# A change to a kernel

A Trainium2 kernel in Tile. Each change is traced through the code before it is run; then its result is given, and at the end why.

## The kernel

This version passes the check below.

~~~python
from contextlib import ExitStack
import concourse.bass as bass
import concourse.tile as tile
from concourse import mybir
from concourse.bass import ds, ts
from concourse.masks import make_identity
from concourse._compat import with_exitstack
FP = mybir.dt.float32
I32 = mybir.dt.int32
AF = mybir.ActivationFunctionType
ALU = mybir.AluOpType
AX = mybir.AxisListType
P = 128
TB = 512
NT = TB // P
SL = 256
EPS = 1e-5
FEW = 5
LAG = 5
ENG = mybir.EngineType
IN_ORDER = {ENG.PE, ENG.DVE, ENG.Activation, ENG.SP}
SYNC = mybir.DependencyInfo(mybir.DependencyClass.Sync, mybir.DependencyReason.DATA)
GROUPS = (12, 4)
@with_exitstack
def kernel_body(
    ctx: ExitStack,
    tc: tile.TileContext,
    x: bass.AP,
    decay: bass.AP,
    wqT: bass.AP,
    wvT: bass.AP,
    wgT: bass.AP,
    woT: bass.AP,
    ln_g: bass.AP,
    ln_b: bass.AP,
    gate_w: bass.AP,
    w1: bass.AP,
    b1: bass.AP,
    w2: bass.AP,
    b2: bass.AP,
    out: bass.AP,
):
    nc = tc.nc
    B, L, D = x.shape
    H = decay.shape[0]
    E, _, F = w1.shape
    NC = D // P
    NF = F // P
    NB = B * L // TB
    BPS = L // TB
    DH = D // H
    assert sum(GROUPS) == NB
    xb = x.rearrange("b (n t p) d -> (b n) p t d", t=NT, p=P)
    ob = out.rearrange("b (n t p) d -> (b n) p t d", t=NT, p=P)
    const = ctx.enter_context(tc.tile_pool(name="const", bufs=1))
    ctx.enter_context(tc.manual_schedule(engines=IN_ORDER))
    work = ctx.enter_context(tc.tile_pool(name="work", bufs=2))
    small = ctx.enter_context(tc.tile_pool(name="small", bufs=2))
    slot = ctx.enter_context(tc.tile_pool(name="slot", bufs=2))
    ROW = D + 8
    KEPT = NC * F + D + NF + 1
    dram = ctx.enter_context(tc.tile_pool(name="dram", bufs=1, space=bass.MemoryType.DRAM))
    ps_a = ctx.enter_context(tc.tile_pool(name="ps_a", bufs=3, space=bass.MemoryType.PSUM))
    ps_y = ctx.enter_context(tc.tile_pool(name="ps_y", bufs=2, space=bass.MemoryType.PSUM))
    ps_s = ctx.enter_context(tc.tile_pool(name="ps_s", bufs=3, space=bass.MemoryType.PSUM))
    lam_col = const.tile([P, NC], FP, tag="lam_col", name="lam_col")
    x_tiles = {}
    WIDE = 5
    wide_done = []
    def wide_tile(name):
        wide_done.append(False)
        t = work.tile([P, NT, D], FP, tag="x", name=name, bufs=WIDE)
        return t, len(wide_done) - 1
    def wide_is_free():
        return wide_done[-WIDE]
    def load_x(i):
        t, k = wide_tile(f"x_{i}")
        nc.sync.dma_start(out=t, in_=xb[i])
        x_tiles[i] = t, k
    def load_square(name, w):
        t = const.tile([P, NC, D], FP, tag=name, name=name)
        nc.sync.dma_start(out=t, in_=w.rearrange("(c p) o -> p c o", p=P))
        return t
    load_x(0)
    lam_row = const.tile([1, H], FP, tag="lam_row", name="lam_row")
    nc.sync.dma_start(out=lam_row, in_=decay[:, 1, :].rearrange("h x -> x h"))
    wv_sb = load_square("wv_sb", wvT)
    wg_sb = load_square("wg_sb", wgT)
    wq_sb = load_square("wq_sb", wqT)
    lng_sb = const.tile([P, NC], FP, tag="lng", name="lng_sb")
    nc.sync.dma_start(out=lng_sb, in_=ln_g)
    lnb_sb = const.tile([P, NC], FP, tag="lnb", name="lnb_sb")
    nc.sync.dma_start(out=lnb_sb, in_=ln_b)
    wo_sb = load_square("wo_sb", woT)
    gw_sb = const.tile([P, NC, E], FP, tag="gw", name="gw_sb")
    nc.sync.dma_start(out=gw_sb, in_=gate_w.rearrange("(c p) e -> p c e", p=P))
    ident = const.tile([P, P], FP, tag="ident", name="ident")
    make_identity(nc, ident)
    ones = const.tile([P, P], FP, tag="ones", name="ones")
    nc.vector.memset(ones, 1.0)
    tri = const.tile([P, P], FP, tag="tri", name="tri")
    nc.gpsimd.memset(tri, 0.0)
    nc.gpsimd.affine_select(
        out=tri, in_=tri, compare_op=ALU.is_gt, fill=-1.0, base=0,
        pattern=[[1, P]], channel_multiplier=-1,
    )
    lam_ch = const.tile([1, H, DH], FP, tag="lam_ch", name="lam_ch")
    nc.vector.tensor_copy(lam_ch, lam_row.unsqueeze(2).broadcast_to([1, H, DH]))
    eps_sb = const.tile([P, 1], FP, tag="eps", name="eps_sb")
    nc.vector.memset(eps_sb, EPS)
    half_neg = const.tile([P, NT, 1], FP, tag="half_neg", name="half_neg")
    nc.vector.memset(half_neg, -0.5)
    rank_sb = const.tile([P, NT, E], FP, tag="rank", name="rank_sb")
    for e in range(E):
        nc.vector.memset(rank_sb[:, :, e : e + 1], float(E - e))
    within = const.tile([P, E, NT + 1], FP, tag="within", name="within")
    nc.vector.memset(within, 1.0)
    nc.vector.memset(within[:, :, 0:1], 0.0)
    takes = []
    for k in range(2):
        takes.append(const.tile([P, E, NT + 1], FP, tag=f"take_{k}", name=f"take_{k}"))
        nc.vector.memset(takes[k][:, :, NT:], 0.0)
    load_x(1)
    load_x(2)
    kept = const.tile([P, E, KEPT], FP, tag="kept", name="kept")
    w2_sb = const.tile([P, E, NF, D], FP, tag="w2_sb", name="w2_sb")
    for e in range(E):
        nc.vector.memset(kept[:, e, KEPT - 1 :], float(E - e))
    def keep(e, after):
        dma = nc.sync.dma_start(
            out=w2_sb[:, e, :, :], in_=w2[e].rearrange("(c p) d -> p c d", p=P)
        )
        if after is not None:
            tc.add_manual_dep(dma.ins, after, SYNC, reason="not all at once")
        at = 0
        for src, n in (
            (w1[e].rearrange("(c p) f -> p c f", p=P), NC),
            (b2[e : e + 1].partition_broadcast(P), 1),
            (b1[:, ts(e, NF)].unsqueeze(1), 1),
        ):
            size = n * src.shape[-1]
            nc.sync.dma_start(
                out=kept[:, e, at : at + size].rearrange("p (c f) -> p c f", c=n), in_=src
            )
            at += size
    MAXS = 21
    m_tab = const.tile([1, MAXS, E], FP, tag="m_tab", name="m_tab")
    nc.gpsimd.iota(m_tab, [[1, MAXS], [0, E]], base=0, channel_multiplier=0,
                   allow_small_or_imprecise_dtypes=True)
    row_tab = const.tile([1, 2, MAXS, E], FP, tag="row_tab", name="row_tab")
    nc.gpsimd.iota(row_tab[:, 1], [[0, MAXS], [1, E]], base=0, channel_multiplier=0,
                   allow_small_or_imprecise_dtypes=True)
    m_rows = const.tile([1, 4, E], FP, tag="m_rows", name="m_rows")
    nc.vector.tensor_scalar_mul(m_rows, m_tab[:, :4, :], float(SL))
    NONE = 2 * TB * max(GROUPS)
    zeros = const.tile([P, 1, D], FP, tag="zeros", name="zeros")
    nc.gpsimd.memset(zeros, 0.0)
    none = const.tile([P, 2 * E - 1, ROW - D], FP, tag="none", name="none")
    nc.gpsimd.iota(none, [[P, 2 * E - 1], [0, ROW - D]], base=NONE, channel_multiplier=1,
                   allow_small_or_imprecise_dtypes=True)
    nc.gpsimd.memset(none[:, :, 1:2], 0.0)
    def put_none(rows, k, n):
        rows = rows.rearrange("(n p) d -> p n d", p=P)
        return (
            nc.gpsimd.dma_start(out=rows[:, :, :D], in_=zeros.broadcast_to([P, n, D])),
            nc.gpsimd.dma_start(out=rows[:, :, D:], in_=none[:, k : k + n, :]),
        )
    no_rows = dram.tile([E * P, ROW], FP, tag="no_rows", name="no_rows")
    number = const.tile([P, NT, ROW - D], FP, tag="number", name="number")
    nc.gpsimd.iota(number, [[2 * P, NT], [0, ROW - D]], base=0, channel_multiplier=2,
                   allow_small_or_imprecise_dtypes=True)
    class Group:
        def __init__(self, k, n_blocks):
            self.k, self.n_blocks = k, n_blocks
            self.full = max(0, 4 * n_blocks - 7)
            self.rest = 8 * n_blocks + 7 - 2 * self.full
            assert self.rest <= MAXS
            self.cap = n_blocks * TB + P
            self.dump = E * self.cap
            rows = self.dump + (E - 1) * P
            self.xs = dram.tile([rows, ROW], FP, tag=f"xs_{k}", name=f"xs_{k}")
            self.ys = dram.tile(
                [NONE + (2 * E - 1) * P, D], FP, tag=f"ys_{k}", name=f"ys_{k}"
            )
            self.first = const.tile([P, E], FP, tag=f"first_{k}", name=f"first_{k}")
            nc.gpsimd.iota(self.first, [[self.cap, E]], base=0, channel_multiplier=0,
                           allow_small_or_imprecise_dtypes=True)
            self.base = self.first
            self.taken = const.tile([1, E], FP, tag=f"taken_{k}", name=f"taken_{k}")
            nc.vector.memset(self.taken, 0.0)
            self.filled = []
            self.stored = []
            self.dumps = const.tile([1, MAXS, 1], FP, tag=f"dumps_{k}", name=f"dumps_{k}")
            nc.vector.tensor_scalar(
                self.dumps, m_tab[:, :, 0:1], float(E - 1 - self.rest), 0.0, ALU.add, ALU.max
            )
            nc.vector.tensor_scalar(
                self.dumps, self.dumps, float(P), float(self.dump), ALU.mult, ALU.add
            )
            self.off = const.tile([1, MAXS, E], FP, tag=f"off_{k}", name=f"off_{k}")
            nc.vector.scalar_tensor_tensor(
                self.off, m_tab, float(P), self.dumps.broadcast_to([1, MAXS, E]),
                ALU.mult, ALU.subtract,
            )
        def put(self, dma, filled=None):
            key = f"xs_{self.k}"
            tc.declare_no_dep(dma.ins, group=key, reason="rows of their own")
            tc.add_to_no_dep_group(key, dma.ins)
            (self.filled if filled is None else filled).append(dma.ins.name)
        def put_none(self, row, e):
            self.put(nc.gpsimd.dma_start(out=self.xs[ds(row, P), :], in_=no_rows[ts(e, P), :]))
        def get(self, dma, writers):
            tc.add_to_no_dep_group(f"xs_{self.k}", dma.ins)
            for name in writers:
                tc.add_manual_dep(dma.ins, name, SYNC, reason="rows written before")
        def store(self, dma):
            key = f"ys_{self.k}"
            tc.declare_no_dep(dma.ins, group=key, reason="rows of their own")
            tc.add_to_no_dep_group(key, dma.ins)
            self.stored.append(dma.ins.name)
    groups = [Group(k, n) for k, n in enumerate(GROUPS)]
    def put_nones(after):
        for dma in put_none(no_rows, 0, E):
            tc.add_manual_dep(dma.ins, after, SYNC, reason="weights come first")
        for gr in groups:
            for dma in put_none(gr.xs[gr.dump :, :], E, E - 1):
                tc.add_manual_dep(dma.ins, after, SYNC, reason="weights come first")
                gr.put(dma)
    place = {}
    for gr in groups:
        for j in range(gr.n_blocks):
            place[len(place)] = (gr, j)
    def rstd_of(var, name, last=False):
        n = var.shape[1]
        r = small.tile([P, n, 1], FP, tag="rstd", name=f"rstd_{name}", bufs=6)
        if last:
            nc.scalar.activation(r, var, AF.Sqrt, bias=eps_sb)
            nc.vector.reciprocal(r, r)
            return r
        nc.vector.tensor_scalar_add(r, var, EPS)
        nc.gpsimd.tensor_tensor(r, r, half_neg[:, :n, :], ALU.pow)
        return r
    def row_stats(src, name):
        mv = small.tile([P, NT, 2], FP, tag="mv", name=f"mv_{name}")
        for t in range(NT):
            st = small.tile([P, 6], FP, tag="bnst", name=f"bnst_{name}_{t}", bufs=4)
            nc.vector.bn_stats(st, src(t))
            nc.vector.bn_aggr(mv[:, t, :], st)
        return mv
    def normalise(dst, src, mv, r, name):
        less = small.tile([P, 2, 1], FP, tag="less2", name=f"less_{name}")
        nc.vector.scalar_tensor_tensor(
            less, mv[:, 2:, 0:1], -1.0, r[:, 2:, :], ALU.mult, ALU.mult
        )
        for t in range(2):
            nc.vector.tensor_scalar(
                dst[:, t, :], src(t), mv[:, t, 0:1], r[:, t, :], ALU.subtract, ALU.mult
            )
        for t in range(2, NT):
            nc.scalar.activation(
                dst[:, t, :], src(t), AF.Identity, bias=less[:, t - 2, :], scale=r[:, t, :]
            )
    def columns_of(src, dst, name):
        for c in range(NC):
            pt = ps_a.tile([P, TB], FP, tag="pa", name=f"pt_{name}_{c}")
            for t in range(NT):
                nc.tensor.transpose(pt[:, ts(t, P)], src[:, t, ts(c, P)], ident)
            nc.scalar.copy(dst[:, c, :], pt)
    def project(w, xT, o, name):
        ps = ps_a.tile([P, TB], FP, tag="pa", name=name)
        for c in range(NC):
            last = nc.tensor.matmul(
                ps, w[:, c, ts(o, P)], xT[:, c, :], start=(c == 0), stop=(c == NC - 1)
            )
        projected[0] = last.ins.name
        return ps
    projected = [None]
    states = {}
    x1s = {}
    slots = []
    def attention(i):
        x_t, x_k = x_tiles.pop(i)
        xT = work.tile([P, NC, TB], FP, tag="xT", name=f"xT_{i}", bufs=1)
        columns_of(x_t, xT, f"x_{i}")
        yield
        state = work.tile([P, NC, TB], FP, tag="state", name=f"state_{i}")
        for o in range(NC):
            v_ps = project(wv_sb, xT, o, f"v_{i}_{o}")
            first = i % BPS == 0
            nc.vector.tensor_tensor_scan(
                state[:, o, :],
                lam_col[:, o : o + 1].broadcast_to([P, TB]),
                v_ps,
                0.0 if first else states[i - 1][:, o, TB - 1 : TB],
                ALU.mult,
                ALU.add,
            )
        states[i] = state
        yield
        gate = work.tile([P, NC, TB], FP, tag="gate", name=f"gate_{i}")
        for o in range(NC):
            g_ps = project(wg_sb, xT, o, f"g_{i}_{o}")
            nc.scalar.activation(gate[:, o, :], g_ps, AF.Tanh, scale=0.5)
            nc.vector.scalar_tensor_tensor(
                gate[:, o, :], gate[:, o, :], 1.0, g_ps, ALU.add, ALU.mult
            )
        yield
        y = work.tile([P, NC, TB], FP, tag="y", name=f"y_{i}", bufs=1)
        for o in range(NC):
            q_ps = project(wq_sb, xT, o, f"q_{i}_{o}")
            nc.vector.tensor_tensor(y[:, o, :], q_ps, state[:, o, :], ALU.mult)
        yield
        yn = work.tile([P, NT, D], FP, tag="y", name=f"yn_{i}", bufs=1)
        yt = []
        for t2 in range(NT // 2):
            pt = ps_y.tile([P, 2, D], FP, tag="py", name=f"yt_{i}_{t2}")
            for u in range(2):
                for c in range(NC):
                    nc.tensor.transpose(
                        pt[:, u, ts(c, P)], y[:, c, ts(2 * t2 + u, P)], ident
                    )
            yt.append(pt)
        mv = row_stats(lambda t: yt[t // 2][:, t % 2, :], f"y{i}")
        r = rstd_of(mv[:, :, 1:2], f"y{i}")
        yield
        normalise(yn, lambda t: yt[t // 2][:, t % 2, :], mv, r, f"y{i}")
        yield
        yg = work.tile([P, NC, TB], FP, tag="yg", name=f"yg_{i}", bufs=1)
        for c in range(NC):
            pt = ps_a.tile([P, TB], FP, tag="pa", name=f"yc_{i}_{c}")
            for t in range(NT):
                nc.tensor.transpose(pt[:, ts(t, P)], yn[:, t, ts(c, P)], ident)
            nc.scalar.activation(
                yg[:, c, :], pt, AF.Identity,
                bias=lnb_sb[:, c : c + 1], scale=lng_sb[:, c : c + 1],
            )
            nc.vector.tensor_tensor(yg[:, c, :], yg[:, c, :], gate[:, c, :], ALU.mult)
        yield
        rr = work.tile([P, NT, ROW], FP, tag="x1", name=f"x1_{i}", bufs=3)
        nc.vector.tensor_scalar_add(rr[:, :, D:], number, float(2 * TB * place[i][1]))
        for t2 in range(NT // 2):
            o_ps = ps_a.tile([P, 2, D], FP, tag="pa", name=f"ao_{i}_{t2}")
            for u in range(2):
                for c in range(NC):
                    nc.tensor.matmul(
                        o_ps[:, u, :], yg[:, c, ts(2 * t2 + u, P)], wo_sb[:, c, :],
                        start=(c == 0), stop=(c == NC - 1),
                    )
            nc.vector.tensor_tensor(
                rr[:, 2 * t2 : 2 * t2 + 2, :D], o_ps, x_t[:, 2 * t2 : 2 * t2 + 2, :], ALU.add
            )
        wide_done[x_k] = True
        x1 = rr
        mv = row_stats(lambda t: rr[:, t, :D], f"a{i}")
        r = rstd_of(mv[:, :, 1:2], f"a{i}")
        yield
        normalise(x1[:, :, :D], lambda t: rr[:, t, :D], mv, r, f"a{i}")
        x1s[i] = x1
        yield
        x1T = work.tile([P, NC, TB], FP, tag="x1T", name=f"x1T_{i}", bufs=1)
        columns_of(x1, x1T, f"x1_{i}")
        yield
        lg_ps = ps_y.tile([P, NT, E], FP, tag="py", name=f"lg_{i}")
        for t in range(NT):
            for c in range(NC):
                nc.tensor.matmul(
                    lg_ps[:, t, :], x1T[:, c, ts(t, P)], gw_sb[:, c, :],
                    start=(c == 0), stop=(c == NC - 1),
                )
        def stat(name):
            return small.tile([P, NT, 1], FP, tag=name, name=f"{name}_{i}")
        def row(name):
            return small.tile([P, NT, E], FP, tag=name, name=f"{name}_{i}")
        def wide(s):
            return s.broadcast_to([P, NT, E])
        m = stat("m")
        nc.vector.tensor_reduce(m, lg_ps, AX.X, ALU.max)
        less = small.tile([P, NT, E + 1], FP, tag="less_lg", name=f"less_lg_{i}")
        nc.vector.tensor_tensor(less[:, :, :E], lg_ps, wide(m), ALU.subtract)
        hot = small.tile([P, 2, NT, E], FP, tag="hot", name=f"hot_{i}")
        eq = row("eq")
        nc.vector.scalar_tensor_tensor(
            eq, less[:, :, :E], 0.0, rank_sb, ALU.is_equal, ALU.mult
        )
        first = x1[:, :, D + 1 : D + 2]
        nc.vector.tensor_reduce(first, eq, AX.X, ALU.max)
        nc.vector.tensor_tensor(hot[:, 0], eq, wide(first), ALU.is_equal)
        rest = row("rest")
        nc.vector.scalar_tensor_tensor(
            rest, hot[:, 0], -3.0e38, less[:, :, :E], ALU.mult, ALU.add
        )
        nc.vector.tensor_reduce(less[:, :, E:], rest, AX.X, ALU.max)
        g = small.tile([P, NT, E + 1], FP, tag="g", name=f"g_{i}")
        nc.scalar.activation(g, less, AF.Exp)
        eq2 = row("eq2")
        nc.vector.tensor_tensor(eq2, rest, wide(less[:, :, E:]), ALU.is_equal)
        nc.vector.tensor_tensor(eq2, eq2, rank_sb, ALU.mult)
        best = stat("best")
        nc.vector.tensor_reduce(best, eq2, AX.X, ALU.max)
        nc.vector.tensor_tensor(hot[:, 1], eq2, wide(best), ALU.is_equal)
        gr, j = place[i]
        taken = takes[i % 2]
        nc.vector.tensor_tensor(
            taken[:, :, :NT].rearrange("p e t -> p t e"), hot[:, 0], hot[:, 1], ALU.add
        )
        upto = small.tile([P, E * (NT + 1)], FP, tag="upto", name=f"upto_{i}")
        nc.vector.tensor_tensor_scan(
            upto, within.rearrange("p e t -> p (e t)"), taken.rearrange("p e t -> p (e t)"),
            0.0, ALU.mult, ALU.add,
        )
        den = stat("den")
        nc.vector.tensor_reduce(den, g[:, :, :E], AX.X, ALU.add)
        nc.vector.scalar_tensor_tensor(den, den, 1e-8, g[:, :, E:], ALU.mult, ALU.add)
        nc.vector.tensor_scalar_add(den, den, 1.0)
        nc.vector.reciprocal(den, den)
        second = x1[:, :, D + 3 : D + 4]
        nc.vector.tensor_tensor(second, g[:, :, E:], den, ALU.mult)
        nc.vector.tensor_tensor(x1[:, :, D + 2 : D + 3], den, second, ALU.subtract)
        yield
        n_ps = ps_y.tile([P, E, NT + 1], FP, tag="py", name=f"n_{i}")
        nc.tensor.matmul(n_ps, ones, upto, start=True, stop=False)
        nc.tensor.matmul(
            n_ps, tri, taken.rearrange("p e t -> p (e t)"), start=False, stop=True
        )
        at = row("at")
        nc.vector.tensor_tensor(
            at, n_ps[:, :, :NT].rearrange("p e t -> p t e"),
            gr.base.unsqueeze(1).broadcast_to([P, NT, E]), ALU.add,
        )
        base = small.tile([P, E], FP, tag=f"base", name=f"base_{i}")
        nc.vector.tensor_tensor(base, n_ps[:, :, NT], gr.base, ALU.add)
        gr.base = base
        nc.vector.tensor_tensor(
            hot, hot, at.unsqueeze(1).broadcast_to([P, 2, NT, E]), ALU.mult
        )
        pos = small.tile([P, 2, NT, 1], I32, tag="pos", name=f"pos_{i}", bufs=3)
        with nc.allow_low_precision(reason="row numbers are whole and below 2 ** 24"):
            nc.vector.tensor_reduce(
                pos.rearrange("p k t o -> p (k t) o"), hot.rearrange("p k t e -> p (k t) e"),
                AX.X, ALU.add,
            )
        filled = gr.filled
        def scatter(t):
            for k in range(2):
                dma = nc.gpsimd.indirect_dma_start(
                    out=gr.xs,
                    out_offset=bass.IndirectOffsetOnAxis(ap=pos[:, k, t, :], axis=0),
                    in_=x1s[i][:, t, :],
                    in_offset=None,
                )
                gr.put(dma, filled)
                if paced[0] is not None:
                    tc.add_manual_dep(dma.ins, paced[0], SYNC, reason="not all at once")
        to_scatter.extend((scatter, t, filled) for t in range(NT))
        schedule(gr, j)
        if i < FEW or j == gr.n_blocks - 1:
            scatter_all()
        yield
    to_scatter = []
    paced = [None]
    def scatter_some():
        if to_scatter:
            scatter, t, _ = to_scatter.pop(0)
            scatter(t)
    def scatter_all():
        paced[0] = None
        while to_scatter:
            scatter_some()
    def schedule(gr, j):
        n = max(0, 4 * (j + 1) - 7) - max(0, 4 * j - 7)
        plan_slots(gr, f"{gr.k}_{j}", n, False)
        if j == gr.n_blocks - 1:
            ends = small.tile([1, E], I32, tag="s_ends", name=f"ends_{gr.k}")
            nc.vector.tensor_copy(ends, gr.base[:1, :])
            for e in range(E):
                row = nc.values_load(
                    ends[:, e : e + 1], engines=[ENG.Pool],
                    min_val=e * gr.cap, max_val=(e + 1) * gr.cap - P,
                )
                gr.put_none(row, e)
            plan_slots(gr, f"{gr.k}_rest", gr.rest, True)
    def plan_slots(gr, name, n, rest):
        if n == 0:
            return
        size = P if rest else SL
        def vec(tag, dtype=FP):
            return small.tile([1, E], dtype, tag=f"s_{tag}", name=f"{tag}_{name}")
        def tab(tag):
            return small.tile([1, MAXS, E], FP, tag=f"s_{tag}", name=f"{tag}_{name}")[:, :n, :]
        def wide(v):
            return v.unsqueeze(1).broadcast_to([1, n, E])
        gone = vec("gone")
        nc.vector.scalar_tensor_tensor(
            gone, gr.taken, float(P), gr.first[:1, :], ALU.mult, ALU.add
        )
        rows = vec("rows", I32)
        nc.vector.scalar_tensor_tensor(
            rows, gr.base[:1, :], float(size - 1 if rest else 0), gone, ALU.add, ALU.subtract
        )
        full = vec("full", I32)
        nc.vector.tensor_single_scalar(
            full, rows, size.bit_length() - 1, ALU.logical_shift_right
        )
        upto = vec("upto")
        nc.vector.tensor_tensor_scan(upto, ones[:1, :E], full, 0.0, ALU.mult, ALU.add)
        below = vec("below")
        nc.vector.tensor_tensor(below, upto, full, ALU.subtract)
        got = tab("got")
        nc.vector.tensor_tensor(got, wide(below), m_tab[:, :n, :], ALU.is_le)
        past = tab("past")
        nc.vector.tensor_tensor(past, wide(upto), m_tab[:, :n, :], ALU.is_le)
        nc.vector.tensor_tensor(got, got, past, ALU.subtract)
        row = vec("row")
        nc.vector.scalar_tensor_tensor(row, below, -float(size), gone, ALU.mult, ALU.add)
        if not rest:
            took = vec("take")
            nc.vector.tensor_reduce(took, got.rearrange("x m e -> x e m"), AX.X, ALU.add)
            nc.vector.scalar_tensor_tensor(
                gr.taken, took, float(size // P), gr.taken, ALU.mult, ALU.add
            )
        off = gr.off if rest else m_rows
        nc.vector.tensor_tensor(row_tab[:, 0, :n, :], wide(row), off[:, :n, :], ALU.add)
        both = small.tile([1, 2, MAXS, E], FP, tag="s_both", name=f"both_{name}", bufs=1)[:, :, :n, :]
        nc.vector.tensor_tensor(
            both, row_tab[:, :, :n, :], got.unsqueeze(1).broadcast_to([1, 2, n, E]), ALU.mult
        )
        plan = small.tile([1, 2, MAXS, 1], I32, tag="s_plan", name=f"plan_{name}", bufs=5)
        with nc.allow_low_precision(reason="row and expert numbers"):
            nc.vector.tensor_reduce(plan[:, :, :n, :], both, AX.X, ALU.add)
        if rest:
            nc.vector.tensor_tensor(
                plan[:, 0, :n, :], plan[:, 0, :n, :], gr.dumps[:, :n, :], ALU.add
            )
        for m in range(n):
            slots.append((gr, f"{name}_{m}", plan, m, size, gr.filled))
        gr.filled = []
    def load_slot(s):
        gr, name, plan, m, size, writers = s
        row = nc.values_load(
            plan[0:1, 0, m, :], engines=[ENG.SP],
            min_val=0, max_val=gr.dump + (E - 1) * P - size,
        )
        xg = slot.tile([P, SL // P, ROW], FP, tag="xg", name=f"xg_{name}", bufs=4)
        xg = xg[:, : size // P, :]
        gr.get(
            nc.sync.dma_start(
                out=xg, in_=gr.xs[ds(row, size), :].rearrange("(p t) d -> p t d", p=P),
            ),
            writers,
        )
        return gr, name, plan, m, size, xg
    def slot_weights(s):
        gr, name, plan, m, size, xg = s
        e = nc.values_load(
            plan[0:1, 1, m, :], engines=[ENG.Activation], min_val=0, max_val=E - 1
        )
        w1_t = slot.tile([P, 1, NC * F], FP, tag="w1", name=f"w1_{name}", bufs=3)
        nc.scalar.copy(w1_t, kept[:, ds(e, 1), : NC * F])
        wb = slot.tile([P, 1, KEPT - NC * F], FP, tag="wb", name=f"wb_{name}", bufs=4)
        nc.scalar.copy(wb, kept[:, ds(e, 1), NC * F :])
        w1_t = w1_t[:, 0, :].rearrange("p (c f) -> p c f", c=NC)
        return gr, name, plan, m, size, xg, w1_t, wb[:, 0, :]
    def slot_columns(s):
        gr, name, plan, m, size, xg, w1_t, wb = s
        xgT = slot.tile([P, NC, SL], FP, tag="xgT", name=f"xgT_{name}")[:, :, :size]
        pt = ps_s.tile([P, NC, SL], FP, tag="ps", name=f"xt_{name}")[:, :, :size]
        for c in range(NC):
            for t in range(size // P):
                nc.tensor.transpose(pt[:, c, ts(t, P)], xg[:, t, ts(c, P)], ident)
        nc.scalar.copy(xgT, pt)
        return gr, name, plan, m, size, xg, xgT, w1_t, wb
    def slot_first(s):
        gr, name, plan, m, size, xg, xgT, w1_t, wb = s
        b1_t = wb[:, D : D + NF]
        hT = slot.tile([P, NF, SL], FP, tag="hT", name=f"hT_{name}")[:, :, :size]
        per = TB // size
        for f0 in range(0, NF, per):
            ph = ps_s.tile([P, per, size], FP, tag="ps", name=f"ph_{name}_{f0}")
            for u in range(per):
                for c in range(NC):
                    nc.tensor.matmul(
                        ph[:, u, :], w1_t[:, c, ts(f0 + u, P)], xgT[:, c, :],
                        start=(c == 0), stop=(c == NC - 1),
                    )
            for u in range(per):
                f = f0 + u
                nc.scalar.activation(
                    hT[:, f, :], ph[:, u, :], AF.Relu, bias=b1_t[:, f : f + 1]
                )
        return gr, name, plan, m, size, xg, hT, wb
    def slot_second(s):
        gr, name, plan, m, size, xg, hT, wb = s
        n_t = size // P
        b2_t = wb[:, :D].unsqueeze(1)
        e = nc.values_load(plan[0:1, 1, m, :], engines=[ENG.PE], min_val=0, max_val=E - 1)
        y = slot.tile([P, SL // P, D], FP, tag="ysl", name=f"ysl_{name}", bufs=4)[:, :n_t, :]
        po = ps_s.tile([P, SL // P, D], FP, tag="ps", name=f"po_{name}")[:, :n_t, :]
        for t in range(n_t):
            for f in range(NF):
                nc.tensor.matmul(
                    po[:, t, :], hT[:, f, ts(t, P)], w2_sb[:, ds(e, 1), f, :],
                    start=(f == 0), stop=(f == NF - 1),
                )
        weight = slot.tile([P, SL // P, 1], FP, tag="weight", name=f"weight_{name}")[:, :n_t, :]
        to = slot.tile([P, SL // P, 1], I32, tag="to", name=f"to_{name}", bufs=4)[:, :n_t, :]
        mine = wb[:, D + NF :]
        nc.vector.scalar_tensor_tensor(
            to, xg[:, :, D + 1 : D + 2], mine, xg[:, :, D : D + 1], ALU.is_equal, ALU.add
        )
        nc.vector.scalar_tensor_tensor(
            weight, xg[:, :, D + 1 : D + 2], mine, xg[:, :, D + 2 : D + 3],
            ALU.is_equal, ALU.mult,
        )
        nc.vector.tensor_tensor(weight, weight, xg[:, :, D + 3 : D + 4], ALU.add)
        nc.vector.tensor_tensor(y, po, b2_t.broadcast_to([P, n_t, D]), ALU.add)
        for t in range(n_t):
            last = nc.vector.scalar_tensor_tensor(
                y[:, t, :], y[:, t, :], weight[:, t, :], xg[:, t, :D], ALU.mult, ALU.add
            )
        paced[0] = last.ins.name
        return gr, size, to, y
    def store_slot(s):
        gr, size, to, y = s
        for t in range(size // P):
            gr.store(nc.gpsimd.indirect_dma_start(
                out=gr.ys,
                out_offset=bass.IndirectOffsetOnAxis(ap=to[:, t, :], axis=0),
                in_=y[:, t, :],
                in_offset=None,
            ))
        left[gr.k] -= size // P
        if left[gr.k] == 0:
            to_load.extend((i, h) for i in place if place[i][0] is gr for h in range(HT))
    HT = NT // 2
    def load_sum(i, h):
        gr, j = place[i]
        if wide_is_free():
            y2, k = wide_tile(f"y2_{i}_{h}")
            y2 = y2.rearrange("p (t k) d -> p t k d", k=2)
        else:
            y2, k = work.tile([P, NT, ROW], FP, tag="x1", name=f"y2_{i}_{h}", bufs=3), None
            y2 = y2.rearrange("p t d -> p (t d)")[:, : NT * D]
            y2 = y2.rearrange("p (t k d) -> p t k d", k=2, d=D)
        dma = nc.sync.dma_start(
            out=y2,
            in_=gr.ys[ts(2 * j + h, TB), :].rearrange("(t p k) d -> p t k d", t=HT, p=P),
        )
        for name in gr.stored:
            tc.add_manual_dep(dma.ins, name, SYNC, reason="rows stored before")
        to_weigh.extend((i, h, t, y2, k) for t in range(HT))
        came.extend([clock[0]] * HT)
    def weigh(i, h, t, y2, k):
        if t == 0:
            stats[i, h] = small.tile([P, HT, 2], FP, tag="mvf", name=f"mvf_{i}_{h}", bufs=WIDE + 1)
        z = y2[:, t, 0, :]
        nc.vector.tensor_tensor(z, z, y2[:, t, 1, :], ALU.add)
        st = small.tile([P, 6], FP, tag="bnst", name=f"bnst_f{i}_{h}_{t}", bufs=4)
        nc.vector.bn_stats(st, z)
        nc.vector.bn_aggr(stats[i, h][:, t, :], st)
        if t == HT - 1:
            to_scale.append((i, h, y2, k))
    def scale_of(i, h, y2, k):
        r = rstd_of(stats[i, h][:, :, 1:2], f"f{i}_{h}", not any(left.values()))
        to_less.append((i, h, y2, k, r))
    def less_of(i, h, y2, k, r):
        less = small.tile([P, HT, 1], FP, tag="less", name=f"less_{i}_{h}", bufs=3)
        nc.vector.scalar_tensor_tensor(
            less, stats[i, h][:, :, 0:1], -1.0, r, ALU.mult, ALU.mult
        )
        to_end.append((i, h, y2, k, r, less))
    def end(i, h, y2, k, r, less):
        for t in range(HT):
            z = y2[:, t, 0, :]
            nc.scalar.activation(z, z, AF.Identity, bias=less[:, t, :], scale=r[:, t, :])
        to_write.append((i, h, y2, k))
    def write_out():
        for k in written:
            wide_done[k] = True
        written.clear()
        for i, h, y2, k in to_write:
            nc.sync.dma_start(out=ob[i][:, ts(h, HT), :], in_=y2[:, :, 0, :])
            if k is not None:
                written.append(k)
        to_write.clear()
    loaded, ready, turned, hidden, out_of = [], [], [], [], []
    to_load, to_weigh, to_scale, to_less = [], [], [], []
    to_end, to_write, written = [], [], []
    stats = {}
    left = {gr.k: 2 * gr.full + gr.rest for gr in groups}
    turn = [0]
    clock = [0]
    came = []
    WAY = 4
    debt = [0.0]
    def load_ahead():
        while slots and len(loaded) + len(ready) + len(turned) < 3:
            if any(slots[0][5] is filled for _, _, filled in to_scatter):
                if loaded or ready or turned:
                    break
                scatter_all()
            loaded.append(load_slot(slots.pop(0)))
    def turn_ahead():
        if not turned:
            weights_ahead()
        if ready and not turned:
            turned.append(slot_columns(ready.pop(0)))
    def weights_ahead():
        if loaded and not ready:
            ready.append(slot_weights(loaded.pop(0)))
    def combining():
        return to_load or to_weigh or to_scale or to_less or to_end or to_write
    def some_combining(n):
        write_out()
        while to_end:
            end(*to_end.pop(0))
        parts = list(to_less)
        to_less.clear()
        for k in range(n):
            if to_load and len(to_weigh) <= 2 * HT and wide_is_free():
                load_sum(*to_load.pop(0))
            elif to_weigh and came[0] + WAY <= clock[0]:
                came.pop(0)
                weigh(*to_weigh.pop(0))
            else:
                debt[0] += n - k
                break
        for part in parts:
            less_of(*part)
        while to_scale:
            scale_of(*to_scale.pop(0))
    def half():
        turn[0] ^= 1
        done, size = 0, P
        if turn[0] or not hidden:
            load_ahead()
            turn_ahead()
            if turned:
                size = done = turned[0][4]
                weights_ahead()
                hidden.append(slot_first(turned.pop(0)))
        if not done and (len(hidden) == 2 or (hidden and not turned and not slots)):
            size = done = hidden[0][4]
            out_of.append(slot_second(hidden.pop(0)))
        elif out_of:
            store_slot(out_of.pop(0))
        if done and not turn[0] and to_scatter:
            far = sum(all(s[5] is not filled for _, _, filled in to_scatter) for s in slots)
            for _ in range(-(-len(to_scatter) // (far + 1))):
                scatter_some()
        load_ahead()
        turn_ahead()
        if not any(left.values()):
            return done
        todo = 3 * len(to_load) + len(to_weigh)
        debt[0] += todo * size / (P * max(1, 2 * sum(left.values()) - 8))
        clock[0] += size // P
        due = int(debt[0])
        debt[0] -= due
        some_combining(due)
        return done
    steps = {i: attention(i) for i in range(NB)}
    next(steps[0])
    lam_flat = lam_ch.rearrange("x h d -> x (h d)")
    lam_ps = ps_a.tile([P, TB], FP, tag="pa", name="lam_ps")
    for c in range(NC):
        nc.tensor.transpose(lam_ps[:, c : c + 1], lam_flat[:, ts(c, P)], ident[:1, :1])
    nc.vector.tensor_copy(lam_col, lam_ps[:, :NC])
    to_keep = list(range(E))
    for i in range(NB + 2):
        now = sum(s[4] for s in slots + loaded) + sum(s[4] for s in ready + turned)
        now = 2 * min(5 * SL, now - SL * min(LAG, max(0, i - FEW)))
        def fill(parts):
            nonlocal now
            if to_keep:
                keep(to_keep.pop(0), projected[0])
            load_ahead()
            done, part = 0, now / parts
            while now > 0 and done < part:
                size = half() or SL
                done += size
                now -= size
        older, old, new, after = (
            steps[j] if 0 <= j < NB else iter(()) for j in (i - 2, i - 1, i, i + 1)
        )
        next(old, None)
        next(new, None)
        next(older, None)
        next(old, None)
        if i > FEW:
            fill(8)
        next(new, None)
        next(older, None)
        if i > FEW:
            fill(7)
        next(old, None)
        fill(6)
        next(new, None)
        if i == 0:
            nc.vector.tensor_scalar_mul(lng_sb, lng_sb, 0.5)
            nc.vector.tensor_scalar_mul(lnb_sb, lnb_sb, 0.5)
        if i == 1:
            put_nones(projected[0])
        fill(5)
        next(old, None)
        if 0 < i < NB - 2:
            load_x(i + 2)
        next(after, None)
        next(older, None)
        fill(4)
        next(old, None)
        fill(3)
        fill(2)
        fill(1)
    while half() or out_of:
        pass
    spare = 3
    while combining():
        while to_load and (wide_is_free() or spare > 0):
            spare -= not wide_is_free()
            load_sum(*to_load.pop(0))
        parts = list(to_less)
        to_less.clear()
        for _ in range(min(HT, len(to_weigh))):
            weigh(*to_weigh.pop(0))
        while to_scale:
            scale_of(*to_scale.pop(0))
        for part in parts:
            less_of(*part)
        while to_end:
            end(*to_end.pop(0))
        write_out()
def kernel(**inputs):
    import numpy as _np
    import concourse.bacc as _bacc
    import concourse.tile as _tile
    from concourse import mybir as _mybir
    from concourse.bass_utils import run_bass_kernel_spmd as _run
    a = {name[3:]: _np.asarray(v) for name, v in inputs.items()}
    def columns(v):
        return v.reshape(-1, P).T
    laid = {
        "x": a["attn_x"],
        "decay": a["attn_decay"],
        "wqT": a["attn_Wq"].T,
        "wvT": a["attn_Wv"].T,
        "wgT": a["attn_Wg"].T,
        "woT": a["attn_Wo"].T,
        "ln_g": columns(a["attn_ln_g"]),
        "ln_b": columns(a["attn_ln_b"]),
        "gate_w": a["ffn_gate_W"],
        "w1": a["ffn_W1"],
        "b1": columns(a["ffn_b1"]),
        "w2": a["ffn_W2"],
        "b2": a["ffn_b2"],
    }
    nc = _bacc.Bacc("TRN2", target_bir_lowering=False, num_devices=1)
    arrays, args = {}, []
    for name, v in laid.items():
        v = _np.ascontiguousarray(v)
        arrays[f"in_{name}_dram"] = v
        args.append(nc.dram_tensor(f"in_{name}_dram", v.shape, _mybir.dt.from_np(v.dtype), kind="ExternalInput").ap())
    args.append(nc.dram_tensor("out_0_dram", laid["x"].shape, _mybir.dt.float32, kind="ExternalOutput").ap())
    with _tile.TileContext(nc) as tc:
        kernel_body(tc, *args)
    r = _run(nc, [arrays], core_ids=[0])
    return r.results[0]["out_0_dram"]
~~~

## The check

Each version is built for the chip and then run in the instruction-level simulator with its race detector on. The run must end, and the outputs must be finite and agree with the reference within bounds. A version can fail by a data race, a semaphore race, a deadlock, NaN or inf, wrong values, a read of memory that it has not written, or a refusal by the build. The simulator fills memory that was never written with NaN and refuses most reads of bytes that still belong to an earlier tile. Tile gives a tile its slot at its first write; tiles of one tag take their slots in the order in which the code first writes them, while other ready work may be reordered; a deadlock over slots is found when the kernel is built. The race detector takes semaphore waits and drains, with what follows from them, as order. Queue order serves between TensorE's matmuls and transposes, except in the row-tile case below; on another engine it does not order a compute instruction's write after an earlier compute instruction's read, whatever the distance. It also counts as data races, when nothing orders them, two engines on one PSUM bank and 32-partition quadrant, reads included; two matmuls from different row tiles of one tiling mode into one bank and quadrant; and two Pool instructions in which different Q7 cores both read or both write the same 16 partitions, the cores being counted from each operand's start partition. A wait on an engine's compute instruction covers its earlier compute instructions. Most reads of SBUF or PSUM bytes last written under another tensor's name are refused, padding included.

## Change 1, to the kernel above

~~~diff
--- before.py
+++ after.py
@@ -531,7 +531,7 @@
             nc.vector.tensor_tensor(
                 plan[:, 0, :n, :], plan[:, 0, :n, :], gr.dumps[:, :n, :], ALU.add
             )
-        for m in range(n):
+        for m in reversed(range(n)):
             slots.append((gr, f"{name}_{m}", plan, m, size, gr.filled))
         gr.filled = []
     def load_slot(s):
@@ -569,6 +569,23 @@
                 nc.tensor.transpose(pt[:, c, ts(t, P)], xg[:, t, ts(c, P)], ident)
         nc.scalar.copy(xgT, pt)
         return gr, name, plan, m, size, xg, xgT, w1_t, wb
+    def unless_none(s, ps, products):
+        gr, name, plan, m, size = s[:5]
+        if size == SL or m < gr.rest - (E - 1):
+            products()
+            return
+        row = nc.values_load(
+            plan[0:1, 0, m, :], engines=[ENG.PE],
+            min_val=0, max_val=gr.dump + (E - 1) * P - size,
+        )
+        with tc.If(row < gr.dump) as rows:
+            products()
+        with rows.Else():
+            n = ps.shape[1] * ps.shape[2] // D
+            nc.tensor.matmul(
+                ps.rearrange("p a b -> p (a b)").rearrange("p (n d) -> p n d", d=D),
+                ones[:1, :], zeros[:1].broadcast_to([1, n, D]), start=True, stop=True,
+            )
     def slot_first(s):
         gr, name, plan, m, size, xg, xgT, w1_t, wb = s
         b1_t = wb[:, D : D + NF]
@@ -576,12 +593,14 @@
         per = TB // size
         for f0 in range(0, NF, per):
             ph = ps_s.tile([P, per, size], FP, tag="ps", name=f"ph_{name}_{f0}")
-            for u in range(per):
-                for c in range(NC):
-                    nc.tensor.matmul(
-                        ph[:, u, :], w1_t[:, c, ts(f0 + u, P)], xgT[:, c, :],
-                        start=(c == 0), stop=(c == NC - 1),
-                    )
+            def units():
+                for u in range(per):
+                    for c in range(NC):
+                        nc.tensor.matmul(
+                            ph[:, u, :], w1_t[:, c, ts(f0 + u, P)], xgT[:, c, :],
+                            start=(c == 0), stop=(c == NC - 1),
+                        )
+            unless_none(s, ph, units)
             for u in range(per):
                 f = f0 + u
                 nc.scalar.activation(
@@ -595,12 +614,14 @@
         e = nc.values_load(plan[0:1, 1, m, :], engines=[ENG.PE], min_val=0, max_val=E - 1)
         y = slot.tile([P, SL // P, D], FP, tag="ysl", name=f"ysl_{name}", bufs=4)[:, :n_t, :]
         po = ps_s.tile([P, SL // P, D], FP, tag="ps", name=f"po_{name}")[:, :n_t, :]
-        for t in range(n_t):
-            for f in range(NF):
-                nc.tensor.matmul(
-                    po[:, t, :], hT[:, f, ts(t, P)], w2_sb[:, ds(e, 1), f, :],
-                    start=(f == 0), stop=(f == NF - 1),
-                )
+        def outputs():
+            for t in range(n_t):
+                for f in range(NF):
+                    nc.tensor.matmul(
+                        po[:, t, :], hT[:, f, ts(t, P)], w2_sb[:, ds(e, 1), f, :],
+                        start=(f == 0), stop=(f == NF - 1),
+                    )
+        unless_none(s, po, outputs)
         weight = slot.tile([P, SL // P, 1], FP, tag="weight", name=f"weight_{name}")[:, :n_t, :]
         to = slot.tile([P, SL // P, 1], I32, tag="to", name=f"to_{name}", bufs=4)[:, :n_t, :]
         mine = wb[:, D + NF :]
~~~

### Trace

1. Hunks in order.
- `for m in reversed(range(n))` in `plan_slots`: the order in which slots of one plan enter `slots`. It touches the list order, and so the order of `load_slot` on SP.
- New `unless_none`: a PE register load from `plan`, a `tc.If` on `row < gr.dump`, and an `Else` with one matmul from `ones[:1, :]` and `zeros[:1]` into a PSUM tile of tag `ps`.
- `slot_first`: the matmuls into `ph` become the closure `units`, passed with `ph`.
- `slot_second`: the matmuls into `po` become `outputs`, passed with `po`.
No pool, tag, or `bufs` changes. SBUF and PSUM space are unchanged: PSUM stays at 3 + 2 + 3 = 8 banks.

2. Sizes. `ps_y` tiles `[P, 2, D]` in fp32 and `y` of `[P, NC, TB]` sharing a tag with `[P, NT, D]` fit D = 256, NC = 2. `rest = 8 * n_blocks + 7 - 2 * full` leaves 7 spare slots, which matches E - 1 with E = 8. For group 0 (12 blocks): full = 41, rest = 103 - 82 = 21 = MAXS. For group 1 (4 blocks): full = 9, rest = 39 - 18 = 21. The shapes themselves are inputs and are not printed; the arithmetic of the passing code holds together with these.

3. Reversed order and the waits of the loads. `gr.get(..., writers)` waits only for the list `gr.filled` of that plan. Does a later plan rely on an earlier one having waited? Yes: the rest plan's list holds only the 8 `put_none` writes, because `gr.filled = []` follows the preceding plan. The scatters are waited for by the preceding plan's loads. At j = 11, n = 41 - 37 = 4, so the queue receives m = 3, 2, 1, 0 of the `_11` plan, then m = 20 down to 0 of the rest plan. The reversal stays inside a plan and every slot of a plan carries the same list object. SP is in `IN_ORDER`, and a wait sits on the issuing sequencer before dispatch (the Trainium skill's DMA page: the SDMA engines do not wait on semaphores). So the first rest load still issues after all those waits. For j = 0, n = 0 returns before the reset, so nothing is lost. At j = 1, n = 1 and reversal changes nothing.

4. The dump rows are now read first of the rest plan, formerly last. Who writes them? `put_nones` at i == 1 writes `gr.xs[gr.dump :, :]` and calls `gr.put(dma)`, which appends to each group's `filled`. For group 0 this happens in the i == 1 trip. Block 1's `schedule` runs two trips later, through `older` (the last step of `attention`), so the list with these writes is attached to a plan with slots long before the rest plan. For group 1 the list is kept until its j = 1 plan. The rest loads follow both. The suspicion closes with `gr.put(dma)`.

5. Do `load_ahead` and `half` depend on m? `slots[0][5] is filled` compares lists, equal for all m of a plan. `far` counts lists too. `now` adds `s[4]`, the size, equal within a plan. `left` is reduced by size // P per slot and starts at 2·41 + 21 = 103 for group 0; the total is the same. Pacing and `scatter_all` therefore occur at the same places. `plan` has `bufs=5`; one plan's slots finish at the same count as before, so the live span of a plan tile is unchanged except for the new PE reads: one in `slot_first`, which comes before the existing PE read in `slot_second`, and one in `slot_second`, just after it.

6. Which slots may be empty? With 4096·n/4 = 1024·n chosen rows, full 256-row slots number at least (1024n - 8·255)/256 > 4n - 8, hence at least 4n - 7: all full slots are real. What is left holds at least 8n - 2·full = rest - 7 slots of 128, so m < rest - 7 = 14 is always real. `m < gr.rest - (E - 1)` matches this. The formula's first factor is better written 2·TB·n = 1024n; the bound is the same.

7. Row of an empty slot. `got` is 0 for all e, so `both` sums to 0, then `gr.dumps` is added: dump + P·max(0, m + 7 - 21), which is dump for m = 14 and dump + 768 for m = 20. Row of a real slot: `off` subtracts the dumps, the later add restores them, giving the first row of that slot, below E·cap = dump. So `row < gr.dump` separates exactly. Bound: max_val = dump + 7·128 - 128 = dump + 768, which m = 20 meets exactly.

8. Values for an empty slot. `xg` holds zeros in D columns, so the true product with `w1` is 0 and the zero matmul gives the same `ph`. In `slot_second` hT = relu(b1), so the old `po` was w2-dependent and the new one is 0: it differs. Does that reach the output? `to` is column D plus a comparison of column D + 1 (0) with `mine` (8 for e = 0): unequal, so `to` is a number from NONE upward. `load_sum` reads `ts(2 * j + h, TB)`, ending at 2·12·512 = 12288 at most, while NONE = 2·512·12 = 12288. The rows are never read. `weight` uses column D + 3, a finite iota value, so y stays finite.

9. Else matmul operands. `ones[:1, :]` is [1, 128]: K = 1, M = 128. `zeros[:1].broadcast_to([1, n, D])` has the same K. For `ph` [P, 4, 128], n = 512 // 256 = 2, N = 512, one bank. For `po` [P, 1, 256], n = 1, N = 256. Both are SBUF fp32 into PSUM fp32. `ones` is written by the Vector memset and `zeros` by the Pool memset, each under its own name, before any slot. `start=True` overwrites and covers all 128 partitions and every column that ACT and DVE read, so no unwritten word remains.

10. Row tiles. K = 1 uses only the first row group. Could it meet a full-array matmul in the same bank? Before a `ps` slot is reused, its ACT or DVE readers must have finished, and those waited for the previous writes. Inside one execution, only one branch runs. Thus no two writes from different row tiles share a bank at once.

11. Is the branch itself sound? The condition register is loaded on PE, and both bodies contain only PE matmuls. `e` in `slot_second` is loaded on PE before the `If`, hence valid inside. The first write of `ph` or `po` falls inside the `If`, and the Else writes the same tile; the reader follows both. The two branches issue different numbers of matmuls (8 against 1), so semaphore counts must be levelled at the join; Tile generates those, and the printed lines place no semaphore by hand. How `tc.If` behaves under `manual_schedule` is not printed.

12. Slot cycles. The `If` is a unit that nothing outside may interleave with. Do its inputs wait on anything written later in code? `units` needs `w1_t` and `xgT`, traced in `slot_weights` and `slot_columns` earlier; the slot of `ph` needs the readers of one of the earlier `ps` tiles, which are activations or Vector ops traced earlier. `outputs` needs `hT` likewise. No cycle appears. The closures are called at once, so `f0` and `ph` are not stale.

13. Weighing. Order, rows, bounds, values and operands all close. The riskiest new access is the Else write into `ph` and `po`, closed by `start=True` over the whole view and by the tile dependence to the reader. What stays open is the builder's handling of a PE-only conditional, where a tile gets its slot inside the branch; nothing printed makes it fail. The forecast is a pass.

Verdict before the run: it passes the check (chance of passing: 68 in 100).

### Result

The version passed the check.

## Why change 1 passed

A near version read memory that it had not written, or went out of bounds:

~~~text
RuntimeError: Attempt to read data for psum tensor ph_0_rest_20_0_7176 (id: 440) accessed memory that's potentially conflicting with
  - ph_0_11_0_2_7091 (line 587, id: 437)
~~~

From that version to this one:

~~~diff
--- before.py
+++ after.py
@@ -1,3 +1,3 @@
-from contextlib import ExitStack, nullcontext
+from contextlib import ExitStack
 import concourse.bass as bass
 import concourse.tile as tile
@@ -570,13 +570,21 @@
         nc.scalar.copy(xgT, pt)
         return gr, name, plan, m, size, xg, xgT, w1_t, wb
-    def unless_none(s):
+    def unless_none(s, ps, products):
         gr, name, plan, m, size = s[:5]
         if size == SL or m < gr.rest - (E - 1):
-            return nullcontext()
+            products()
+            return
         row = nc.values_load(
             plan[0:1, 0, m, :], engines=[ENG.PE],
             min_val=0, max_val=gr.dump + (E - 1) * P - size,
         )
-        return tc.If(row < gr.dump)
+        with tc.If(row < gr.dump) as rows:
+            products()
+        with rows.Else():
+            n = ps.shape[1] * ps.shape[2] // D
+            nc.tensor.matmul(
+                ps.rearrange("p a b -> p (a b)").rearrange("p (n d) -> p n d", d=D),
+                ones[:1, :], zeros[:1].broadcast_to([1, n, D]), start=True, stop=True,
+            )
     def slot_first(s):
         gr, name, plan, m, size, xg, xgT, w1_t, wb = s
@@ -586,5 +594,5 @@
         for f0 in range(0, NF, per):
             ph = ps_s.tile([P, per, size], FP, tag="ps", name=f"ph_{name}_{f0}")
-            with unless_none(s):
+            def units():
                 for u in range(per):
                     for c in range(NC):
@@ -593,4 +601,5 @@
                             start=(c == 0), stop=(c == NC - 1),
                         )
+            unless_none(s, ph, units)
             for u in range(per):
                 f = f0 + u
@@ -606,5 +615,5 @@
         y = slot.tile([P, SL // P, D], FP, tag="ysl", name=f"ysl_{name}", bufs=4)[:, :n_t, :]
         po = ps_s.tile([P, SL // P, D], FP, tag="ps", name=f"po_{name}")[:, :n_t, :]
-        with unless_none(s):
+        def outputs():
             for t in range(n_t):
                 for f in range(NF):
@@ -613,4 +622,5 @@
                         start=(f == 0), stop=(f == NF - 1),
                     )
+        unless_none(s, po, outputs)
         weight = slot.tile([P, SL // P, 1], FP, tag="weight", name=f"weight_{name}")[:, :n_t, :]
         to = slot.tile([P, SL // P, 1], I32, tag="to", name=f"to_{name}", bufs=4)[:, :n_t, :]
~~~

The easiest place to break is the PSUM tile of an empty slot. For it, `row < gr.dump` is false: the plan row of m = 20 is `gr.dump` + 768. The products are then skipped, yet `nc.scalar.activation(` in `slot_first` and the Vector add of `po` in `slot_second` still read the tile.

The near version had only `return tc.If(row < gr.dump)`. Its message names the read of `ph_0_rest_20_0` on bytes last written as `ph_0_11_0_2`. Because of `reversed(range(n))`, m = 20 is the first slot of the rest plan, so the first conditional tile was also an unwritten one. The rule comes from the check and the message: most reads of bytes last written under another tensor's name are refused.

Here `with rows.Else():` issues one matmul with `start=True` into the same tile. `ones[:1, :]` gives all 128 partitions. `zeros[:1].broadcast_to([1, n, D])` gives 512 columns for `ph` (n = 2) and 256 for `po` (n = 1). Either branch therefore writes every word that is read, under the tile's own name.

Zeros are harmless as values: the empty slot's results go to rows from `NONE` = 12288 upward, while `load_sum` reads only rows below 12288. The PSUM page says a `first_mm` matmul overwrites what it writes, so old contents do not enter. A chip run is not run.

The trace in hindsight. The forecast was right. Step 9 decided it: the Else matmul covers every partition and column that ScalarE and VectorE read, so "no unwritten word remains". Steps 7 and 8 support it with the test on `gr.dump` and the unread rows of `ys`. No step that the forecast rests on proved false; the count of 8 against 1 in step 11 is that of `units` only, since `outputs` issues NF matmuls against 1. Step 11 left the builder's handling of `tc.If` under `manual_schedule` open, and step 13 left open how a tile gets its slot inside a branch; the pass settles both for this build and the simulator only. Step 2 took D = 256 and E = 8 from arithmetic, since the input shapes are not printed.

To carry over. When matmuls are put under a runtime condition and the readers of their PSUM tile stay outside it, check that the other branch writes every word those readers take, under the same tile, and that the substituted values reach no output.
